# Scatter phase starts adding into partial-sum tables while others are still being cleared: per-table clear semaphores, an unrolled early section, and matching waits

A Trainium2 kernel in raw Bass, reviewed for correctness before it was run.

## The reference

~~~python
import numpy as np
import jax
import jax.numpy as jnp
def _softmax(x, axis=-1):
    return jax.nn.softmax(x, axis=axis)
def _gelu(x):
    return jax.nn.gelu(x, approximate=True)
def _silu(x):
    return jax.nn.silu(x)
def _sigmoid(x):
    return jax.nn.sigmoid(x)
def _layernorm(x, axis=-1, eps=1e-05):
    m = jnp.mean(x, axis=axis, keepdims=True)
    v = jnp.var(x, axis=axis, keepdims=True)
    return (x - m) / jnp.sqrt(v + eps)
def _scatter_add(tgt, idx, src, axis=0):
    return tgt.at[idx].add(src)
def _segment_sum(src, seg, n):
    return jax.ops.segment_sum(src, seg, n)
kernel_name = 'mk_gnn_resnorm_d2_gnn_r8_f06fcd'
def setup_inputs(seed: int=0):
    np.random.seed(seed)
    _w = jnp.asarray
    def _rec_inputs():
        import jax
        import jax.numpy as jnp
        _gk = jax.random.key(seed)
        x = -0.0003713 + 1 * jax.random.normal(jax.random.fold_in(_gk, 1), (12500, 128), jnp.float32)
        _s = jax.random.randint(jax.random.fold_in(_gk, 2), (100000,), 0, 12500, jnp.int32)
        _d = jax.random.randint(jax.random.fold_in(_gk, 3), (100000,), 0, 12500, jnp.int32)
        _loop = jnp.arange(12500, dtype=jnp.int32)
        src = jnp.concatenate([_s, _d, _loop])
        dst = jnp.concatenate([_d, _s, _loop])
        _o = jnp.argsort(dst, stable=True)
        src = src[_o]
        dst = dst[_o]
        edge_attr_128 = -8.16379e-05 + 0.999858 * jax.random.normal(jax.random.fold_in(_gk, 12), (212500, 128), jnp.float32)
        edge_weight = jax.random.uniform(jax.random.fold_in(_gk, 13), (212500,), jnp.float32, 0.0, 1)
        return (x, src, dst, edge_attr_128, edge_weight)
    x, src, dst, edge_attr_128, edge_weight = _rec_inputs()
    def _L0_gnn_setup():
        import jax, jax.numpy as jnp
        import numpy as np
        N_NODES = 12500
        key = jax.random.key(seed)
        k1, k2, k3, k4, k5 = jax.random.split(key, 5)
        E = 400000
        F_IN, F_OUT = (128, 128)
        x = jax.random.normal(k1, (N_NODES, F_IN), dtype=jnp.float32)
        row = jax.random.randint(k2, (E,), 0, N_NODES, dtype=jnp.int32)
        col = jax.random.randint(k3, (E,), 0, N_NODES, dtype=jnp.int32)
        edge_vals = jax.random.uniform(k4, (E,), dtype=jnp.float32)
        limit = float(np.sqrt(6.0 / (F_IN + F_OUT)))
        W = jax.random.uniform(k5, (F_IN, F_OUT), dtype=jnp.float32, minval=-limit, maxval=limit)
        b = jnp.zeros((F_OUT,), dtype=jnp.float32)
        return {'x': x, 'row': row, 'col': col, 'edge_vals': edge_vals, 'W': W, 'b': b}
    _L0_gnn_all = _L0_gnn_setup()
    _L0_gnn_in = {k: v for k, v in _L0_gnn_all.items() if k in ('W', 'b')}
    del _L0_gnn_all
    def _L1_gnn_setup():
        import jax, jax.numpy as jnp
        import numpy as np
        LN_EPS = 1e-05
        N, E, D = (6250, 100000, 128)
        H = 4 * D
        key = jax.random.key(seed)
        ks = jax.random.split(key, 8)
        h = jax.random.normal(ks[0], (N, D), dtype=jnp.float32)
        e_ij = jax.random.normal(ks[1], (E, D), dtype=jnp.float32)
        src = jax.random.randint(ks[2], (E,), 0, N, dtype=jnp.int32)
        dst = jax.random.randint(ks[3], (E,), 0, N, dtype=jnp.int32)
        W1 = jax.random.normal(ks[4], (D, H), dtype=jnp.float32) / np.sqrt(D)
        b1 = jnp.zeros((H,), dtype=jnp.float32)
        W2 = jax.random.normal(ks[5], (H, D), dtype=jnp.float32) / np.sqrt(H)
        b2 = jnp.zeros((D,), dtype=jnp.float32)
        gamma = jnp.ones((D,), dtype=jnp.float32)
        beta = jnp.zeros((D,), dtype=jnp.float32)
        return {'h': h, 'e_ij': e_ij, 'src': src, 'dst': dst, 'W1': W1, 'b1': b1, 'W2': W2, 'b2': b2, 'gamma': gamma, 'beta': beta}
    _L1_gnn_all = _L1_gnn_setup()
    _L1_gnn_in = {k: v for k, v in _L1_gnn_all.items() if k in ('W1', 'b1', 'W2', 'b2', 'gamma', 'beta')}
    del _L1_gnn_all
    return {'x': x, 'src': src, 'dst': dst, 'edge_attr_128': edge_attr_128, 'edge_weight': edge_weight, 'L0_gnn_W': _L0_gnn_in['W'], 'L0_gnn_b': _L0_gnn_in['b'], 'L1_gnn_W1': _L1_gnn_in['W1'], 'L1_gnn_b1': _L1_gnn_in['b1'], 'L1_gnn_W2': _L1_gnn_in['W2'], 'L1_gnn_b2': _L1_gnn_in['b2'], 'L1_gnn_gamma': _L1_gnn_in['gamma'], 'L1_gnn_beta': _L1_gnn_in['beta']}
def reference(x, src, dst, edge_attr_128, edge_weight, L0_gnn_W, L0_gnn_b, L1_gnn_W1, L1_gnn_b1, L1_gnn_W2, L1_gnn_b2, L1_gnn_gamma, L1_gnn_beta):
    import jax
    import jax.numpy as jnp
    def _L0_gnn_ref(x, row, col, edge_vals, W, b):
        import jax, jax.numpy as jnp
        import numpy as np
        N_NODES = 12500
        gathered = edge_vals[:, None] * x[col]
        ax = jax.ops.segment_sum(gathered, row, num_segments=N_NODES)
        return ax @ W + b
    def _L1_gnn_ref(h, e_ij, src, dst, W1, b1, W2, b2, gamma, beta):
        import jax, jax.numpy as jnp
        import numpy as np
        LN_EPS = 1e-05
        N = h.shape[0]
        neigh = jax.ops.segment_sum(h[src], dst, num_segments=N)
        u_edge = jax.ops.segment_sum(e_ij, dst, num_segments=N)
        u = neigh + u_edge
        hid = jax.nn.relu(u @ W1 + b1)
        out = hid @ W2 + b2 + h
        mean = jnp.mean(out, axis=-1, keepdims=True)
        var = jnp.var(out, axis=-1, keepdims=True)
        normed = (out - mean) * jax.lax.rsqrt(var + LN_EPS)
        return normed * gamma + beta
    x = _layernorm(x + _L0_gnn_ref(x, src, dst, edge_weight, L0_gnn_W, L0_gnn_b), axis=-1)
    x = _layernorm(x + _L1_gnn_ref(x, edge_attr_128, src, dst, L1_gnn_W1, L1_gnn_b1, L1_gnn_W2, L1_gnn_b2, L1_gnn_gamma, L1_gnn_beta), axis=-1)
    return x
_drawn_inputs = setup_inputs
def setup_inputs(seed=0):
    import zlib
    import numpy as np
    out = dict(_drawn_inputs(seed))
    spreads = {'L0_gnn_b': (0.0, 0.1),
     'L1_gnn_b1': (0.0, 0.767),
     'L1_gnn_b2': (0.0, 0.537),
     'L1_gnn_gamma': (1.0, 0.2),
     'L1_gnn_beta': (0.0, 0.1)}
    factors = {}
    for name, (base, spread) in spreads.items():
        noise = np.random.default_rng([zlib.crc32(name.encode()), seed]).standard_normal(out[name].shape)
        drawn = base * np.exp(spread * noise) if base else spread * noise
        out[name] = jnp.asarray(drawn.astype(out[name].dtype))
    for name, factor in factors.items():
        out[name] = (out[name] * factor).astype(out[name].dtype)
    return out
~~~

## The kernel before

This version passed the check below.

Parts that the change does not touch are left out, as marked.

~~~python
import concourse.bass as bass
from concourse import mybir
from contextlib import ExitStack
F32 = mybir.dt.float32
I32 = mybir.dt.int32
ALU = mybir.AluOpType
ACT = mybir.ActivationFunctionType
AX = mybir.AxisListType
P = 128
COLS = 8
GROUP = COLS * P
HALF = 4
WIN = 128
TABLES = 4
DEPTH = 4
EPS = 1e-5
class Shapes:
    def __init__(self, x, edge_attr, w1):
        self.nodes, self.feat = x.shape
        self.edges = edge_attr.shape[0]
        self.hidden = w1.shape[1]
        assert self.feat == P and self.hidden % P == 0
        self.groups = 2 * -(-self.edges // (2 * GROUP))
        self.cols = self.groups * COLS
        self.pads = self.groups * GROUP - self.edges
        self.tail = self.edges - (self.groups - 1) * GROUP
        assert 0 < self.tail < GROUP
        self.rows = P * (-(-self.nodes // P) + 1)
        self.zero_repeats = next(n for n in range(10, 0, -1) if self.nodes % n == 0)
        self.spare_len = self.rows - self.nodes
        assert self.spare_len <= self.nodes // self.zero_repeats
        self.chunk = HALF * P
        self.chunks = -(-self.nodes // self.chunk)
        self.lag = self.groups // 2 - HALF * (self.chunks - 1)
        assert self.lag > 0
        assert self.chunks % DEPTH == 1
def allocator(nc, ctx, whole):
    sb = lambda name, shape, dt=F32: ctx.enter_context(nc.sbuf_tensor(name, shape, dt))
    ps = lambda name, shape: ctx.enter_context(nc.psum_tensor(name, shape, F32))
    sem = lambda name: whole.enter_context(nc.semaphore(name))
    return sb, ps, sem
class Kept:
    def __init__(self, nc, ctx, s):
        sb, _, self_sem = allocator(nc, ctx, ctx)
        self.whole = ctx
        self.ident = sb("ident", [P, P])
        self.ones = sb("ones", [P, P])
        self.earlier = sb("earlier", [P, P])
        self.iota = sb("iota", [P, P])
        self.spare = sb("spare", [P, 1])
        self.src_f = sb("src_f", [P, s.cols + 3 * HALF])
        self.dst_f = sb("dst_f", [P, s.cols])
        self.rel = sb("rel", [P, s.cols + 2 * HALF])
        self.weight = sb("weight", [P, s.cols])
        self.base = sb("base", [1, s.groups], I32)
        self.outside = sb("outside", [1, 1], I32)
        self.w = sb("w_sb", [P, P])
        self.b = sb("b_sb", [1, P])
        self.w1 = sb("w1_sb", [P, s.hidden])
        self.b1 = sb("b1_sb", [P, s.hidden // P])
        self.w2 = sb("w2_sb", [P, s.hidden // P, P])
        self.b2 = sb("b2_sb", [1, P])
        self.gamma = sb("gamma_sb", [1, P])
        self.beta = sb("beta_sb", [1, P])
        self.b_all = sb("b_all", [P, P])
        self.gamma_all = sb("gamma_all", [P, P])
        self.beta_all = sb("beta_all", [P, P])
        self.eps = sb("eps_sb", [P, 1])
        self.src_over = sb("src_over", [P, s.cols])
        self.zeros = sb("zeros_sb", [P, s.nodes // s.zero_repeats])
        self.turn = self_sem("turn")
        self.zeros_set = self_sem("zeros_set")
        self.cleared = self_sem("cleared")
def passed(engine, kept):
    engine.sem_inc(kept.turn)
def spare_rows(s, table):
    return table[s.nodes:s.rows, :].rearrange("r f -> (r f)").rearrange("(p c) -> p c", p=P)
def prepare(nc, s, kept, src, dst, weight, w, b, w1, b1, w2, b2, gamma, beta, x1_rows, tables):
    with ExitStack() as ctx:
        sb, ps, sem = allocator(nc, ctx, kept.whole)
        src_i = sb("src_i", [P, s.cols], I32)
        dst_i = sb("dst_i", [P, s.cols], I32)
        base_f = sb("base_f", [1, s.groups])
        under = sb("under", [P, s.cols])
        over = sb("over", [P, s.cols])
        count = sb("count", [P, 1])
        ps_base = ps("ps_base", [P, 512])
        ps_count = ps("ps_count", [P, 512])
        ps_gamma = ps("ps_gamma", [P, 512])
        consts_set = sem("consts_set")
        masks_ready = sem("masks_ready")
        indices_loaded = sem("indices_loaded")
        weights_loaded = sem("weights_loaded")
        rows_zeroed = sem("rows_zeroed")
        floats_ready = sem("floats_ready")
        base_ready = sem("base_ready")
        base_spread = sem("base_spread")
        rel_ready = sem("rel_ready")
        marks_ready = sem("marks_ready")
        marks_joined = sem("marks_joined")
        count_ready = sem("count_ready")
        total_ready = sem("total_ready")
        least_ready = sem("least_ready")
        early_ready = sem("early_ready")
        least = sb("least", [1, s.groups])
        early = sb("early", [1, s.groups])
        early_count = sb("early_count", [1, 1])
        gamma_spread = sem("gamma_spread")
        finished = sem("finished")
        block = ctx.enter_context(nc.Block())
        @block.sync
        def _(sp):
            sp.dma_start(src_i[:], src).then_inc(indices_loaded, 16)
            sp.dma_start(dst_i[:], dst).then_inc(indices_loaded, 16)
            sp.dma_start(kept.weight[:], weight).then_inc(weights_loaded, 16)
            sp.dma_start(kept.w[:], w).then_inc(weights_loaded, 16)
            sp.dma_start(kept.w1[:], w1).then_inc(weights_loaded, 16)
            sp.dma_start(kept.w2[:], w2.rearrange("(j p) f -> p j f", p=P)).then_inc(weights_loaded, 16)
            sp.dma_start(kept.b1[:], b1).then_inc(weights_loaded, 16)
            for row, vector in ((kept.b, b), (kept.b2, b2), (kept.gamma, gamma), (kept.beta, beta)):
                sp.dma_start(row[:], vector).then_inc(weights_loaded, 16)
            sp.wait_ge(weights_loaded, 16 * 9)
        @block.scalar
        def _(act):
            act.wait_ge(kept.zeros_set, 1)
            act.dma_start(spare_rows(s, x1_rows), kept.zeros[:, 0:s.spare_len]).then_inc(rows_zeroed, 16)
            for table in tables:
                nodes = table[0:s.nodes, :].rearrange("r f -> (r f)").rearrange("(p r c) -> p r c", p=P, r=s.zero_repeats)
                act.dma_start(nodes, kept.zeros[:].unsqueeze(1).to_broadcast([P, s.zero_repeats, s.nodes // s.zero_repeats]))\
                   .then_inc(kept.cleared, 16)
            act.wait_ge(rows_zeroed, 16)
        @block.gpsimd
        def _(pool):
            pool.memset(kept.ident[:], 0.0).then_inc(consts_set, 1)
            pool.memset(kept.ones[:], 1.0).then_inc(consts_set, 1)
            pool.memset(kept.eps[:], EPS).then_inc(consts_set, 1)
            pool.wait_ge(consts_set, 3)
            pool.affine_select(out=kept.ident[:], in_=kept.ident[:], compare_op=ALU.not_equal, fill=1.0,
                               base=0, pattern=[[-1, P]], channel_multiplier=1).then_inc(masks_ready, 1)
            pool.affine_select(out=kept.earlier[:], in_=kept.ones[:], compare_op=ALU.is_gt, fill=0.0,
                               base=0, pattern=[[-1, P]], channel_multiplier=1).then_inc(masks_ready, 1)
            pool.iota(kept.iota[:], pattern=[[1, P]], base=0, channel_multiplier=0,
                      allow_small_or_imprecise_dtypes=True).then_inc(masks_ready, 1)
            pool.iota(least[:].rearrange("p (j u) -> p j u", u=2), pattern=[[P, s.groups // 2], [0, 2]],
                      base=P * (1 - s.lag), channel_multiplier=0,
                      allow_small_or_imprecise_dtypes=True).then_inc(least_ready, 1)
            pool.iota(kept.spare[:], pattern=[[1, 1]], base=s.nodes, channel_multiplier=1,
                      allow_small_or_imprecise_dtypes=True).then_inc(masks_ready, 1)
        @block.vector
        def _(dve):
            dve.memset(kept.zeros[:], 0.0).then_inc(kept.zeros_set, 1)
            dve.memset(kept.src_f[:, s.cols:], 0.0).then_inc(floats_ready, 1)
            dve.memset(kept.rel[:, s.cols:], 0.0).then_inc(floats_ready, 1)
            dve.wait_ge(indices_loaded, 32)
            dve.tensor_copy(kept.src_f[:, 0:s.cols], src_i[:]).then_inc(floats_ready, 1)
            dve.tensor_copy(kept.dst_f[:], dst_i[:]).then_inc(floats_ready, 1)
            dve.wait_ge(floats_ready, 4)
# ... lines 158 to 166 left out
            dve.wait_ge(rel_ready, 1)
            dve.tensor_scalar(under[:], kept.rel[:, 0:s.cols], 0.0, None, ALU.is_lt).then_inc(marks_ready, 1)
            dve.tensor_scalar(over[:], kept.rel[:, 0:s.cols], float(WIN - 1), None, ALU.is_gt).then_inc(marks_ready, 1)
            dve.wait_ge(marks_ready, 2)
            dve.tensor_tensor(under[:], under[:], over[:], ALU.add).then_inc(marks_joined, 1)
            dve.wait_ge(marks_joined, 1)
            dve.reduce_sum(count[:], under[:], AX.X).then_inc(count_ready, 1)
# ... lines 174 to 179 left out
            dve.scalar_tensor_tensor(out=kept.outside[:], in0=ps_count[0:1, 0:1], scalar=float(-s.pads),
                                     in1=early_count[:], op0=ALU.add, op1=ALU.add).then_inc(finished, 1)
            dve.wait_ge(gamma_spread, 1)
            dve.tensor_copy(kept.gamma_all[:], ps_gamma[:, 0:P]).then_inc(finished, 1)
            dve.tensor_copy(kept.beta_all[:], ps_gamma[:, P:2 * P]).then_inc(finished, 1)
            dve.tensor_copy(kept.b_all[:], ps_gamma[:, 2 * P:3 * P]).then_inc(finished, 1)
            dve.wait_ge(masks_ready, 4)
            dve.tensor_scalar(kept.src_over[:], kept.src_f[:, 0:s.cols], kept.spare[:], None, ALU.subtract).then_inc(finished, 1)
            dve.wait_ge(finished, 5)
        @block.tensor
# ... lines 190 to 199 left out
def load_edge_group(sp, s, edge_attr, out, g, loaded, lots_loaded):
    if not isinstance(g, int) or g < s.groups - 1:
        rows = edge_attr[bass.ds(g * GROUP, GROUP), :].rearrange("(p k) f -> p (k f)", p=P)
        sp.dma_start(out, rows).then_inc(loaded, 16)
        return
    whole, part = divmod(s.tail, COLS)
# ... lines 206 to 214 left out
    for to, rows in lots:
        sp.dma_start(to, rows).then_inc(lots_loaded, 16)
    sp.wait_ge(lots_loaded, 16 * len(lots))
    sp.sem_inc(loaded, 16)
def general_edges(nc, s, kept, name, rows_from, gather_at, limit, scatter_at, edge_attr, table):
    with ExitStack() as ctx:
        sb, ps, sem = allocator(nc, ctx, kept.whole)
# ... lines 222 to 259 left out
        def _(pool):
            with pool.Fori(0, s.groups) as g:
                for k in range(COLS):
                    n = g * COLS + (k + 1)
                    pool.wait_ge(index_ready, n)
                    passed(pool, kept)
                    pool.indirect_dma_start(rows[:], None, rows_from, bass.IndirectOffsetOnAxis(index[:, 0:1], 0)).then_inc(rows_gathered, 16)
                    pool.wait_ge(target_ready, n)
                    passed(pool, kept)
                    pool.wait_ge(summed_ready, n)
                    passed(pool, kept)
                    pool.indirect_dma_start(table, bass.IndirectOffsetOnAxis(target[:, 0:1], 0), summed[:], None,
                                            compute_op=ALU.add).then_inc(rows_added, 16)
                    pool.wait_ge(rows_added, n * 16)
                    passed(pool, kept)
        @block.vector
        def _(dve):
            with dve.Fori(0, s.groups) as g:
# ... lines 278 to 280 left out
                for k in range(COLS):
                    n = g * COLS + (k + 1)
                    col = bass.ds(g * COLS + k, 1)
                    dve.tensor_scalar(index[:], gather_at[:, col], float(limit), None, ALU.min).then_inc(index_ready, 1)
                    dve.tensor_scalar(to[:], scatter_at[:, col], float(s.nodes), None, ALU.min).then_inc(to_ready, 1)
                    dve.wait_ge(at_spread, n)
                    dve.tensor_scalar(same[:], ps_at[:, 0:P], to[:], None, ALU.is_equal).then_inc(same_ready, 1)
                    dve.wait_ge(same_ready, n)
                    dve.tensor_tensor(repeat[:], same[:], kept.earlier[:], ALU.mult).then_inc(repeat_ready, 1)
# ... lines 290 to 294 left out
                    dve.wait_ge(step_ready, n)
                    dve.tensor_tensor(target[:], step[:], to[:], ALU.add).then_inc(target_ready, 1)
                    dve.wait_ge(rows_gathered, n * 16)
                    if edge_attr is None:
                        dve.tensor_scalar(value[:], rows[:], kept.weight[:, col], None, ALU.mult).then_inc(value_ready, 1)
                    else:
                        dve.tensor_tensor(value[:], rows[:], attr[:, k * P:(k + 1) * P], ALU.add).then_inc(value_ready, 1)
                    dve.wait_ge(rows_added, n * 16)
                    passed(dve, kept)
# ... lines 304 to 319 left out
def scatter_edges(nc, s, kept, x, tables):
    halves = 2 * s.groups
    with ExitStack() as ctx:
# ... lines 323 to 352 left out
        block = ctx.enter_context(nc.Block())
        def steps(engine, one):
            with engine.Fori(0, s.groups // 2) as j:
                for u in range(2):
# ... lines 357 to 359 left out
        def _(sp):
            with sp.Fori(0, s.groups // 2) as j:
                for u in range(2):
                    sp.wait_ge(rows_summed, j * 4 + (2 * u + 2))
                    passed(sp, kept)
                    first = sp.value_load(kept.base[0:1, bass.ds(j * 2 + u, 1)], min_val=0, max_val=s.nodes - WIN)
                    sp.dma_start(window[:, u, :], x[bass.ds(first, WIN), :]).then_inc(window_loaded[u], 16)
        @block.tensor
        def _(pe):
# ... lines 369 to 377 left out
            def one(j, u, h, n):
# ... lines 379 to 385 left out
                if h == 0:
                    pe.wait_ge(window_loaded[u], j * 16 + 16)
                pe.wait_ge(rows_ready, n + 1)
                pe.wait_ge(mixed_ready, n + 1)
                for t in range(HALF):
# ... lines 391 to 396 left out
        def _(dve):
# ... lines 398 to 400 left out
            def one(j, u, h, n):
                q = 2 * u + h
                cols = bass.ds(n * HALF, HALF)
                dve.wait_ge(mix_summed, n + 1)
                for t in range(HALF):
                    col = bass.ds(n * HALF + t, 1)
                    dve.tensor_scalar(hot[:, h, t, :], iota[:], kept.rel[:, col], kept.weight[:, col],
                                      ALU.is_equal, ALU.mult).then_inc(hot_ready, 1)
                dve.wait_ge(at_spread, n + 2)
                for t in range(HALF):
                    dve.scalar_tensor_tensor(out=repeat[:, t, :], in0=ps_at[h][:, t * P:(t + 1) * P],
                                             scalar=kept.src_f[:, bass.ds(n * HALF + t, 1)], in1=kept.earlier[:],
                                             op0=ALU.is_equal, op1=ALU.mult, accum_out=repeats[:, t:t + 1]).then_inc(repeats_ready, 1)
                dve.tensor_tensor(same[:, h], ps_at[h][:].rearrange("p (t e) -> p t e", e=P),
                                  kept.src_f[:, cols].unsqueeze(2).to_broadcast([P, HALF, P]), ALU.is_equal).then_inc(same_ready, 1)
                dve.wait_ge(repeats_ready, n * HALF + HALF)
                dve.scalar_tensor_tensor(out=back[:], in0=repeats[:], scalar=1.0, in1=kept.src_over[:, cols],
                                         op0=ALU.min, op1=ALU.mult).then_inc(back_ready, 1)
                dve.wait_ge(turns, n * HALF + HALF)
                dve.wait_ge(back_ready, n + 1)
                dve.tensor_tensor(target[:, q], kept.src_f[:, cols], back[:], ALU.subtract).then_inc(target_ready, 1)
            steps(dve, one)
        @block.scalar
        def _(act):
            act.sem_inc(rows_ready, 2)
            def take(n, i):
                act.activation(at[:, i, :], kept.src_f[:, bass.ds(n * HALF, HALF)], ACT.Copy).then_inc(at_ready, 1)
            take(0, 0)
            def one(j, u, h, n):
                act.wait_ge(at_spread, n + 1)
                passed(act, kept)
                take(n + 1, 1 - h)
                act.wait_ge(rows_summed, n + 3)
                act.wait_ge(mix_summed, n + 3)
                act.activation(mixed[:, h], ps_mix[h][:].rearrange("p (t e) -> p t e", e=P), ACT.Copy).then_inc(mixed_ready, 1)
                act.wait_ge(rows_summed, n + 5)
                act.wait_ge(turns, n * HALF + HALF)
                act.activation(rows[:, 2 * u + h], ps_rows[h][:].rearrange("p (t f) -> p t f", f=P), ACT.Copy).then_inc(rows_ready, 1)
            steps(act, one)
        @block.gpsimd
        def _(pool):
            pool.sem_inc(turns, 3 * HALF)
            for t in range(TABLES):
                pool.dma_start(spare_rows(s, tables[t]), kept.zeros[:, 0:s.spare_len]).then_inc(added[t], 16)
            pool.wait_ge(kept.cleared, 16 * TABLES)
            def one(j, u, h, n):
                q = 2 * u + h
                pool.wait_ge(rows_ready, n + 3)
                passed(pool, kept)
                pool.wait_ge(target_ready, n + 1)
                passed(pool, kept)
                for t in range(HALF):
                    pool.wait_ge(added[t], n * 16 + 16)
                    pool.sem_inc(turns, 1)
                    pool.indirect_dma_start(tables[t], bass.IndirectOffsetOnAxis(target[:, q, t:t + 1], 0), rows[:, q, t, :],
                                            None, compute_op=ALU.add).then_inc(added[t], 16)
            steps(pool, one)
            for t in range(TABLES):
                pool.wait_ge(added[t], 16 * (halves + 1))
def gather_edges(nc, s, kept, x1_rows, edge_attr, ut, x1_sb, out):
    J = s.hidden // P
    with ExitStack() as ctx:
        sb, ps, sem = allocator(nc, ctx, kept.whole)
        index = sb("r_index", [P, 4, HALF], I32)
        rows = sb("r_rows", [P, 4, HALF, P])
        attr = sb("r_attr", [P, 2, COLS * P])
        hot = sb("r_hot", [P, 4, HALF, WIN])
        ps_sum = [ps(f"r_ps_sum{i}", [P, HALF * P]) for i in range(2)]
        index_ready = sem("r_index_ready")
        rows_gathered = [sem(f"r_rows_gathered{i}") for i in range(4)]
        attr_loaded = [sem(f"r_attr_loaded{i}") for i in range(2)]
        lots_loaded = sem("r_lots_loaded")
        hot_ready = sem("r_hot_ready")
        used = sem("r_used")
        sums_cleared = sem("r_sums_cleared")
        sums_added = sem("r_sums_added")
        hid = sb("r_hid", [P, J, P])
        own_bank = ps("r_own_bank", [P, 4 * P])
        iota, unit = own_bank[:, 0:P], own_bank[:, P:2 * P]
        val = own_bank[:, 2 * P:4 * P].rearrange("p (k f) -> p k f", k=2)
        iota_ready = sem("r_iota_ready")
        y = sb("r_y", [P, P])
        stats = sb("r_stats", [P, 2, 6])
        both = sb("r_both", [P, 2, 2])
        sd = sb("r_sd", [P, 2])
        rsd = sb("r_rsd", [P, 2])
# ... lines 487 to 501 left out
        block = ctx.enter_context(nc.Block())
        def steps(engine, one, beside):
            def pair(j, block):
                for q in range(4):
# ... lines 506 to 527 left out
        def _(pool):
            with pool.Fori(0, s.groups // 2) as j:
                for q in range(4):
# ... lines 531 to 535 left out
                    for t in range(HALF):
                        pool.indirect_dma_start(rows[:, q, t, :], None, x1_rows,
                                                bass.IndirectOffsetOnAxis(index[:, q, t:t + 1], 0)).then_inc(rows_gathered[q], 16)
        @block.tensor
        def _(pe):
# ... lines 541 to 555 left out
            def beside(q, i, first, slot):
                if q == 0:
                    pe.wait_ge(sums_added, 2 * s.lag + 2 + i * 2 if not isinstance(i, int) else s.groups + 2)
                    for j in range(J):
                        done = pe.matmul(ps_hid[:, j * P:(j + 1) * P], kept.w1[:, j * P:(j + 1) * P], ut[:, bass.ds(first, P)],
# ... lines 561 to 569 left out
        def _(act):
            def indices(n, q):
                act.activation(index[:, q, :], kept.src_f[:, bass.ds(n * HALF, HALF)], ACT.Copy).then_inc(index_ready, 1)
            def one(j, u, h, n, beside):
                act.wait_ge(used, n + 4)
# ... lines 575 to 577 left out
            def beside(q, i, first, slot):
# ... lines 579 to 586 left out
                if q == 3:
                    act.wait_ge(y_ready, i + 1)
                    passed(act, kept)
                    if isinstance(i, int):
                        act.wait_ge(y_stored, 16 * i + 16)
                    act.dma_start(out[bass.ds(first, P), :], y[:]).then_inc(y_stored, 16)
            act.sem_inc(y_stored, 16)
            for n in range(3):
# ... lines 595 to 599 left out
        def _(dve):
            dve.sem_inc(sums_added, 2)
            dve.memset(ut[:], 0.0).then_inc(sums_cleared, 1)
            def heat(n, q):
                for t in range(HALF):
                    col = bass.ds(n * HALF + t, 1)
                    dve.tensor_scalar(hot[:, q, t, :], iota, kept.rel[:, col], None, ALU.is_equal).then_inc(hot_ready, 1)
            def one(j, u, h, n, beside):
                dve.wait_ge(used, n + 3)
                heat(n + 2, (2 * u + h + 2) % 4)
                beside()
                if h == 1:
# ... lines 612 to 616 left out
                    passed(dve, kept)
                    dve.tensor_tensor(into, into, ps_sum[u][:, 0:WIN], ALU.add).then_inc(sums_added, 1)
            def moments(k, i):
                dve.wait_ge(val_ready[k], i + 1)
# ... lines 621 to 630 left out
            def beside(q, i, first, slot):
                own = x1_sb[:, bass.ds(slot, 1), :].rearrange("p t f -> p (t f)")
                if q == 2:
                    dve.wait_ge(mlp_ready, i + 1)
                    dve.tensor_tensor(val[:, 0, :], ps_out[:, 0:P], own, ALU.add).then_inc(val_ready[0], 1)
                    moments(0, i)
                if q == 3:
# ... lines 638 to 640 left out
                    dve.wait_ge(scaled, i + 1)
                    dve.tensor_tensor(unit, unit, kept.beta_all[:], ALU.add).then_inc(shifted, 1)
                    dve.wait_ge(shifted, i + 1)
                    dve.tensor_tensor(val[:, 1, :], unit, own, ALU.add).then_inc(val_ready[1], 1)
                    moments(1, i)
                    dve.wait_ge(y_stored, i * 16 + 16)
# ... lines 647 to 654 left out
def first_norm(nc, s, kept, x, x1_sb, tables, x1_rows):
    T = len(tables)
    with ExitStack() as ctx:
# ... lines 658 to 683 left out
        def start(c):
            return last if isinstance(c, int) and c == s.chunks - 1 else c * s.chunk
        def rows(table, c):
            return table[bass.ds(start(c), s.chunk), :].rearrange("(t p) f -> p t f", p=P)
        def each(engine, ahead, one):
# ... lines 689 to 695 left out
        def _(sp):
            def load_parts(c, q):
                for t in range(T):
                    sp.dma_start(part[:, q, t], rows(tables[t], c)).then_inc(part_loaded[q], 16)
            def load_x(c, q):
                sp.dma_start(xin[:, q], rows(x, c)).then_inc(xin_loaded[q], 16)
            def step(c, q):
                if not isinstance(c, int) or c + DEPTH < s.chunks:
# ... lines 704 to 708 left out
                if isinstance(c, int) and c == s.chunks:
                    sp.wait_ge(x1_stored, 16 * (c - 1))
                sp.dma_start(rows(x1_rows, c - 1), x1_sb[:, bass.ds((c - 1) * HALF, HALF), :]).then_inc(x1_stored, 16)
                if not isinstance(c, int) or c + DEPTH - 1 < s.chunks:
                    load_x(c + (DEPTH - 1), (q + DEPTH - 1) % DEPTH)
# ... lines 714 to 718 left out
            if s.chunks > 2 * DEPTH:
                with sp.Fori(1, s.chunks // DEPTH - 1) as j:
                    for q in range(DEPTH):
                        step(j * DEPTH + (q + 1 - DEPTH), (q + 1) % DEPTH)
# ... lines 723 to 726 left out
        def _(pe):
            pe.sem_inc(out_ready, 2)
            def summed(c, q):
                u = q % 2
# ... lines 731 to 733 left out
                        done = pe.matmul(ps_axt[u][:, t * P:(t + 1) * P], part[:, q, k, t, :], kept.ident[:],
                                         start=k == 0, stop=k == T - 1)
                done.then_inc(axt_summed, 1)
            def product(c, q):
                u = q % 2
                pe.wait_ge(axt_ready, c + 1)
                for t in range(HALF):
                    done = pe.matmul(ps_out[u][:, t * P:(t + 1) * P], axt[:, u, t * P:(t + 1) * P], kept.w[:], start=True, stop=True)
                done.then_inc(out_ready, 1)
            each(pe, summed, product)
        @block.scalar
        def _(act):
            def copied(c, q):
                u = q % 2
                act.wait_ge(out_ready, c + 1)
                act.wait_ge(axt_summed, c + 1)
                act.activation(axt[:, u, :], ps_axt[u][:], ACT.Copy).then_inc(axt_ready, 1)
            def rooted(c, q):
                u = q % 2
                act.wait_ge(both_ready, c * HALF + HALF)
                act.activation(sd[:, u, :], both[:, u, :, 1], ACT.Sqrt, bias=kept.eps[:]).then_inc(sd_ready, 1)
            each(act, copied, rooted)
        @block.vector
        def _(dve):
            def moments(c, q):
                u = q % 2
                dve.wait_ge(biased, c + 1)
                if not isinstance(c, int):
                    dve.wait_ge(x1_ready, c * HALF)
                    passed(dve, kept)
                dve.wait_ge(out_ready, c + 3)
                dve.tensor_tensor(h[:, u], ps_out[u][:].rearrange("p (t f) -> p t f", f=P), xin[:, q], ALU.add).then_inc(h_ready, 1)
                dve.wait_ge(h_ready, c + 1)
                passed(dve, kept)
                for t in range(HALF):
                    dve.bn_stats(stats[:, u, t, :], h[:, u, t, :]).then_inc(stats_ready, 1)
                dve.wait_ge(stats_ready, c * HALF + HALF)
                passed(dve, kept)
                for t in range(HALF):
                    dve.bn_aggr(both[:, u, t, :], stats[:, u, t, :]).then_inc(both_ready, 1)
            def normed(c, q):
                u = q % 2
                dve.wait_ge(sd_ready, c + 1)
                dve.reciprocal(rsd[:, u, :], sd[:, u, :]).then_inc(rsd_ready, 1)
                dve.wait_ge(rsd_ready, c + 1)
                passed(dve, kept)
                for t in range(HALF):
                    to = x1_sb[:, bass.ds(c * HALF + t, 1), :].rearrange("p t f -> p (t f)")
                    dve.tensor_scalar(to, h[:, u, t, :], both[:, u, t, 0:1], rsd[:, u, t:t + 1],
                                      ALU.subtract, ALU.mult).then_inc(x1_ready, 1)
            dve.sem_inc(x1_ready, HALF)
            each(dve, moments, normed)
        @block.gpsimd
        def _(pool):
            def add_bias(c, q):
                pool.wait_ge(xin_loaded[q], (c - q) * (16 // DEPTH) + 16)
                passed(pool, kept)
                pool.tensor_tensor(xin[:, q], xin[:, q], kept.b_all[:].unsqueeze(1).to_broadcast([P, HALF, P]), ALU.add).then_inc(biased, 1)
            add_bias(0, 0)
            with pool.Fori(0, s.chunks // DEPTH) as j:
                for q in range(DEPTH):
                    add_bias(j * DEPTH + (q + 1), (q + 1) % DEPTH)
def perceptron(nc, s, kept, ut, x1_sb, out):
    J = s.hidden // P
    with ExitStack() as ctx:
        sb, ps, sem = allocator(nc, ctx, kept.whole)
        hid = sb("hid", [P, J, s.chunk])
# ... lines 801 to 859 left out
        def _(dve):
# ... lines 861 to 874 left out
            def one(c, u):
                own = x1_sb[:, bass.ds(c * HALF, HALF), :]
                dve.wait_ge(mlp_ready, c + 2)
                dve.tensor_tensor(h[:], ps_out[u][:].rearrange("p (t f) -> p t f", f=P), own, ALU.add).then_inc(h_ready, 1)
                dve.wait_ge(h_ready, c + 1)
                passed(dve, kept)
# ... lines 881 to 883 left out
                dve.wait_ge(scaled, c + 1)
                dve.tensor_tensor(g[:], g[:], kept.beta_all[:].unsqueeze(1).to_broadcast([P, HALF, P]), ALU.add).then_inc(shifted, 1)
                dve.wait_ge(shifted, c + 1)
                dve.tensor_tensor(h[:], g[:], own, ALU.add).then_inc(joined, 1)
                dve.wait_ge(joined, c + 1)
                passed(dve, kept)
# ... lines 890 to 909 left out
def transposed_sums(nc, s, kept, u_table, ut):
    with ExitStack() as ctx:
# ... lines 912 to 918 left out
        def start(c):
            return s.nodes - s.chunk if isinstance(c, int) else c * s.chunk
        def each(engine, one):
            with engine.Fori(0, s.chunks - 1) as c:
                one(c)
            one(s.chunks - 1)
        @block.sync
        def _(sp):
            def one(c):
                sp.dma_start(rows[:], u_table[bass.ds(start(c), s.chunk), :].rearrange("(t p) f -> p t f", p=P)).then_inc(rows_loaded, 16)
                sp.wait_ge(copied, c + 1)
                passed(sp, kept)
            each(sp, one)
        @block.tensor
        def _(pe):
            def one(c):
                pe.wait_ge(rows_loaded, c * 16 + 16)
                for t in range(HALF):
                    done = pe.matmul(ps_t[:, t * P:(t + 1) * P], rows[:, t, :], kept.ident[:], start=True, stop=True)
                done.then_inc(turned, 1)
            each(pe, one)
        @block.vector
        def _(dve):
            def one(c):
                dve.wait_ge(turned, c + 1)
                passed(dve, kept)
                dve.tensor_copy(ut[:, bass.ds(start(c), s.chunk)], ps_t[:]).then_inc(copied, 1)
            each(dve, one)
            dve.wait_ge(copied, s.chunks)
def zero_spare_rows(nc, s, kept, tables):
    with ExitStack() as ctx:
        sb, ps, sem = allocator(nc, ctx, kept.whole)
        spare_zeroed = sem("spare_zeroed")
        block = ctx.enter_context(nc.Block())
        @block.sync
        def _(sp):
            for table in tables:
                sp.dma_start(spare_rows(s, table), kept.zeros[:, 0:s.spare_len]).then_inc(spare_zeroed, 16)
            sp.wait_ge(spare_zeroed, 16 * len(tables))
            sp.wait_ge(kept.cleared, 16 * len(tables))
def zero_tables(nc, s, kept, name, tables):
    with ExitStack() as ctx:
        sb, ps, sem = allocator(nc, ctx, kept.whole)
        zeros = sb(f"{name}_zeros", [P, s.rows])
        zeros_set = sem(f"{name}_zeros_set")
        zeroed = sem(f"{name}_zeroed")
        block = ctx.enter_context(nc.Block())
        @block.vector
        def _(dve):
            dve.memset(zeros[:], 0.0).then_inc(zeros_set, 1)
        @block.sync
        def _(sp):
            sp.wait_ge(zeros_set, 1)
            for table in tables:
                sp.dma_start(table.rearrange("(p c) f -> p (c f)", p=P), zeros[:]).then_inc(zeroed, 16)
            sp.wait_ge(zeroed, 16 * len(tables))
def gnn(nc, x, src, dst, edge_attr, weight, w, b, w1, b1, w2, b2, gamma, beta, out):
    s = Shapes(x, edge_attr, w1)
    scratch = lambda name: nc.dram_tensor(name, (s.rows, s.feat), F32, kind="Internal").ap()
    tables = [scratch(f"ax_part{t}") for t in range(TABLES)]
    x1_rows, u_table = scratch("x1_rows"), scratch("u_table")
    with ExitStack() as ctx:
        kept = Kept(nc, ctx, s)
        prepare(nc, s, kept, src, dst, weight, w, b, w1, b1, w2, b2, gamma, beta, x1_rows, tables)
        outside = lambda: nc.values_load(kept.outside[0:1, 0:1], min_val=0, max_val=s.edges)
        with nc.If(outside() > 0):
            zero_spare_rows(nc, s, kept, tables)
            general_edges(nc, s, kept, "g0", x, kept.dst_f, s.nodes - 1, kept.src_f, None, tables[0])
        with nc.Else():
            scatter_edges(nc, s, kept, x, tables)
        x1_sb = ctx.enter_context(nc.sbuf_tensor("x1_sb", [P, s.chunks * HALF, P], F32))
        first_norm(nc, s, kept, x, x1_sb, tables, x1_rows)
        ut = ctx.enter_context(nc.sbuf_tensor("ut", [P, s.nodes], F32))
        with nc.If(outside() > 0):
            zero_tables(nc, s, kept, "z1", [u_table])
            general_edges(nc, s, kept, "g1", x1_rows, kept.src_f, s.nodes, kept.dst_f, edge_attr, u_table)
            transposed_sums(nc, s, kept, u_table, ut)
            perceptron(nc, s, kept, ut, x1_sb, out)
        with nc.Else():
            gather_edges(nc, s, kept, x1_rows, edge_attr, ut, x1_sb, out)
def kernel(**inputs):
# ... lines 1000 to 1024 left out
    aps = [nc.dram_tensor(f"{k}_dram", a.shape, mybir.dt.from_np(a.dtype), kind="ExternalInput").ap()
           for k, a in arrays.items()]
    y = nc.dram_tensor("y_dram", arrays["x"].shape, F32, kind="ExternalOutput").ap()
# ... lines 1028 to 1031 left out
~~~

## The change

The scatter phase used to hold its first accumulating DMA until all four partial-sum tables had been zeroed. The change gives each table its own clear semaphore and unrolls the first eight halves of the gpsimd loop. `early_table` sends the first tiles to table 0 alone, then to two tables, then to three, so that adds overlap the remaining clears. The steady loop then resumes with one tile per table, its `added[t]` thresholds offset by the number of early adds each table received.

~~~diff
--- before.py
+++ after.py
@@ -13,8 +13,15 @@
 WIN = 128
 TABLES = 4
 DEPTH = 4
 EPS = 1e-5
+EARLY = 8
+def early_table(i):
+    for k in range(1, TABLES):
+        if i < 5 * k:
+            return i % k
+        i -= 5 * k
+    return i % TABLES
 class Shapes:
     def __init__(self, x, edge_attr, w1):
         self.nodes, self.feat = x.shape
         self.edges = edge_attr.shape[0]
@@ -69,9 +76,9 @@
         self.src_over = sb("src_over", [P, s.cols])
         self.zeros = sb("zeros_sb", [P, s.nodes // s.zero_repeats])
         self.turn = self_sem("turn")
         self.zeros_set = self_sem("zeros_set")
-        self.cleared = self_sem("cleared")
+        self.cleared = [self_sem(f"cleared{t}") for t in range(TABLES)]
 def passed(engine, kept):
     engine.sem_inc(kept.turn)
 def spare_rows(s, table):
     return table[s.nodes:s.rows, :].rearrange("r f -> (r f)").rearrange("(p c) -> p c", p=P)
@@ -123,12 +130,12 @@
         @block.scalar
         def _(act):
             act.wait_ge(kept.zeros_set, 1)
             act.dma_start(spare_rows(s, x1_rows), kept.zeros[:, 0:s.spare_len]).then_inc(rows_zeroed, 16)
-            for table in tables:
+            for t, table in enumerate(tables):
                 nodes = table[0:s.nodes, :].rearrange("r f -> (r f)").rearrange("(p r c) -> p r c", p=P, r=s.zero_repeats)
                 act.dma_start(nodes, kept.zeros[:].unsqueeze(1).to_broadcast([P, s.zero_repeats, s.nodes // s.zero_repeats]))\
-                   .then_inc(kept.cleared, 16)
+                   .then_inc(kept.cleared[t], 16)
             act.wait_ge(rows_zeroed, 16)
         @block.gpsimd
         def _(pool):
             pool.memset(kept.ident[:], 0.0).then_inc(consts_set, 1)
@@ -441,23 +448,36 @@
         def _(pool):
             pool.sem_inc(turns, 3 * HALF)
             for t in range(TABLES):
                 pool.dma_start(spare_rows(s, tables[t]), kept.zeros[:, 0:s.spare_len]).then_inc(added[t], 16)
-            pool.wait_ge(kept.cleared, 16 * TABLES)
-            def one(j, u, h, n):
-                q = 2 * u + h
+            def add(q, tile, t):
+                pool.indirect_dma_start(tables[t], bass.IndirectOffsetOnAxis(target[:, q, tile:tile + 1], 0), rows[:, q, tile, :],
+                                        None, compute_op=ALU.add).then_inc(added[t], 16)
+            adds = [1] * TABLES
+            for n in range(EARLY):
                 pool.wait_ge(rows_ready, n + 3)
-                passed(pool, kept)
                 pool.wait_ge(target_ready, n + 1)
-                passed(pool, kept)
-                for t in range(HALF):
-                    pool.wait_ge(added[t], n * 16 + 16)
+                for tile in range(HALF):
+                    t = early_table(n * HALF + tile)
+                    if adds[t] == 1:
+                        pool.wait_ge(kept.cleared[t], 16)
+                    pool.wait_ge(added[t], 16 * adds[t])
                     pool.sem_inc(turns, 1)
-                    pool.indirect_dma_start(tables[t], bass.IndirectOffsetOnAxis(target[:, q, t:t + 1], 0), rows[:, q, t, :],
-                                            None, compute_op=ALU.add).then_inc(added[t], 16)
-            steps(pool, one)
+                    add(n % 4, tile, t)
+                    adds[t] += 1
+            with pool.Fori(EARLY // 4, s.groups // 2) as j:
+                for q in range(4):
+                    n = j * 4 + q
+                    pool.wait_ge(rows_ready, n + 3)
+                    passed(pool, kept)
+                    pool.wait_ge(target_ready, n + 1)
+                    passed(pool, kept)
+                    for t in range(TABLES):
+                        pool.wait_ge(added[t], n * 16 + 16 * (adds[t] - EARLY))
+                        pool.sem_inc(turns, 1)
+                        add(q, t, t)
             for t in range(TABLES):
-                pool.wait_ge(added[t], 16 * (halves + 1))
+                pool.wait_ge(added[t], 16 * (halves - EARLY + adds[t]))
 def gather_edges(nc, s, kept, x1_rows, edge_attr, ut, x1_sb, out):
     J = s.hidden // P
     with ExitStack() as ctx:
         sb, ps, sem = allocator(nc, ctx, kept.whole)
@@ -757,9 +777,9 @@
         def _(dve):
             def moments(c, q):
                 u = q % 2
                 dve.wait_ge(biased, c + 1)
-                if not isinstance(c, int):
+                if not isinstance(c, int) or c > 0:
                     dve.wait_ge(x1_ready, c * HALF)
                     passed(dve, kept)
                 dve.wait_ge(out_ready, c + 3)
                 dve.tensor_tensor(h[:, u], ps_out[u][:].rearrange("p (t f) -> p t f", f=P), xin[:, q], ALU.add).then_inc(h_ready, 1)
@@ -954,9 +974,10 @@
         def _(sp):
             for table in tables:
                 sp.dma_start(spare_rows(s, table), kept.zeros[:, 0:s.spare_len]).then_inc(spare_zeroed, 16)
             sp.wait_ge(spare_zeroed, 16 * len(tables))
-            sp.wait_ge(kept.cleared, 16 * len(tables))
+            for t in range(len(tables)):
+                sp.wait_ge(kept.cleared[t], 16)
 def zero_tables(nc, s, kept, name, tables):
     with ExitStack() as ctx:
         sb, ps, sem = allocator(nc, ctx, kept.whole)
         zeros = sb(f"{name}_zeros", [P, s.rows])
~~~

## The check

The check is the build for the chip, then a run in the instruction-level simulator with its race detector on. The run must end, and the outputs must be finite and agree with the reference within bounds. The ways it can end:

A. it passes
B. a data race: two accesses to the same memory (SBUF, PSUM or DRAM) that nothing orders, a PSUM bank conflict among them
C. a semaphore race: a wait that different increments can meet, or an increment or clear that is not ordered with a wait and can change what the wait sees
D. deadlock or hang: instructions wait on each other for ever, whether the build finds the cycle, the simulator stops, or the run times out
E. NaN or inf turns up in an output or on the way
F. wrong values: finite, but they differ from the reference by more than the check allows
G. a read of memory that was never written or still holds another tile's data, or an access out of bounds
H. the build refuses the kernel: no space, an operand or instruction that the hardware rules do not allow, or a check of the builder such as low-precision accumulation
I. the chip stops the program with an error

## The review, before the run

Sizes: 212500 edges give `groups` = 208 and `halves` = 416. `EARLY * HALF` is 32 unrolled tiles, and `Fori(2, 104)` covers halves 8 to 415. Sorted edges at about 17 per node fit the 128-row window, so `scatter_edges` should be the branch taken.

**Early tile-to-table map.**
- Tiles 0–4 go to table 0.
- Tiles 5–14 alternate between tables 0 and 1.
- Tiles 15–29 cycle through tables 0, 1 and 2.
- Tiles 30 and 31 go to tables 0 and 1.

The early adds number 16, 11, 5 and 0, so `adds` ends as [17, 12, 6, 1].

**Clear against first add (least trusted).** Each table's node rows are zeroed by a DMA on the scalar queue, signalled only by `.then_inc(kept.cleared[t], 16)`. The old code waited for all four clears. The new code waits only in the unrolled part, under `if adds[t] == 1: pool.wait_ge(kept.cleared[t], 16)`.

Table 0 gets that wait at tile 0, table 1 at tile 6 and table 2 at tile 17. Table 3 never comes up in 32 tiles, so `cleared[3]` is never waited on in this branch. Its first add is tile 35, in the steady loop at n = 8, t = 3.

The wait there is `added[3] >= 8*16 + 16*(1-8)` = 16. The spare-row DMA alone meets it, and that DMA covers only rows 12500 and up. Nothing else orders the clear: `prepare` ends its scalar stream with `act.wait_ge(rows_zeroed, 16)`, which concerns `x1_rows`. The only other wait on `cleared` is in `zero_spare_rows`, on the other branch.

The Trainium skill's "DMA: Bandwidth & Descriptors" says that only a completion semaphore orders dependent DMAs, and that a write landing inside an accumulate's read-modify-write is lost. The 12500 node rows of `tables[3]` therefore have a plain write and accumulating writes with no order between them. Even if the clear usually finishes during the 35 preceding adds, a detector that follows waits should report it.

**`added[t]` counts: safe.** Early waits are `16 * adds[t]` with one add in flight per table. The steady wait starts at `16 * adds[t]` for n = 8 and rises by 16 per half. The final wait is `16*(408 + adds[t])`: 6800, 6720, 6624 and 6544, equal to the increments issued.

**Reuse of `rows` and `target`: safe.** DVE and ACT wait `turns >= 4n+4`. With the initial 12, this means every tile of half n-3 has passed its `added` wait. Slot n%4 is free only if each tile of half n-4 has a same-table successor by the end of half n-3. The tight cases hold:
- 13→15 and 15→18, in halves 3 and 4;
- 27→30, in halves 6 and 7;
- 28→31, 29→34, 30→32 and 31→33, from half 7 to at latest half 8.

The turn follows the wait in gpsimd order, so the ordering chain is complete.

**Producers: safe.** `rows_ready >= n+3` accounts for the initial 2, and `target_ready >= n+1` is unchanged. The slot `n % 4` equals the old `2*u+h`.

**Deadlock: none found.** The clears depend only on `zeros_set`. Turns advance with each add, and no clear depends on the scatter.

**`first_norm`: safe.** `x1_ready >= 4c` means chunks up to c-2 are normalised. DVE issued those earlier, so the wait can be met for any integer c > 0, and it only adds order.

**General branch: safe.** `zero_spare_rows` waits on all four `cleared[t]`.

**Build and numerics.** There are three more semaphores and no new buffers, and shapes and dtypes are unchanged. Redistributing tiles alters only fp32 summation order, because `first_norm` sums all four tables. No new source of NaN appears.

Chances: A 9%, B 82%, C 3%, D 1%, E 1%, F 2%, G 1%, H 1%, I 0%.

Forecast: B.

## The result

The version failed with a data race.

~~~text
RaceCondition: Single-core race (core 0)
READ(ax_part3) without proper synchronization with prior op WRITE(ax_part3) that updates cleared3 to 16, but this READ only waited on cleared3 >= 0. Both are SDMA packets (numbered per (queue, engine) ring, over the whole run, in the order their producers registered them): prior is packets on HWDGE queue of Activation (qActDynamicHW) engines 0,1,2,3,4,5,6,7,8,9,10,11,12,13,14,15 (#4 on engine 0); current is packet #39 on SWDGE queue 0 (qPoolDynamic) engine 0: different DMA queues, and nothing but a waited semaphore orders packets across queues. Remedy: wait the earlier DMA's semaphore before i [cut]
Prior Instruction I-71 : ACT DMACopy out=[dt.float32@ax_part3_set:[[1250, 1280], [1, 1], [1, 1250]]] in=[dt.float32@zeros_sb_set:[[1250, 128], [0, 10], [1, 1250]]] queue=qActDynamicHW mode=Copy oob_is_err=True cce_op=AluOpType.bypass single_packet=False ant_dge_precooked=False  update:S[cleared3]+=16
Current Instruction I-1470 :  PL DMACopy out=[dt.float32@ax_part3_set:[[128, 12672], [1, 128]]] in=[dt.float32@s_rows_set+384:[[2048, 128], [1, 128]], dt.int32@s_target_set+3:[[16, 128], [1, 1]], R[Pool_last_index_1468]] queue=qPoolDynamic mode=Copy oob_is_err=True cce_op=AluOpType.add single_packet=False ant_dge_precooked=False  update:S[s_added3]+=16
~~~

## The repair

A later version passed the same check. Against the failing version:

~~~diff
--- before.py
+++ after.py
@@ -14,19 +14,19 @@
 TABLES = 4
 DEPTH = 4
 EPS = 1e-5
 EARLY = 8
 def early_table(i):
     for k in range(1, TABLES):
         if i < 5 * k:
             return i % k
         i -= 5 * k
-    return i % TABLES
+    return TABLES - 1 - i % TABLES
 class Shapes:
     def __init__(self, x, edge_attr, w1):
         self.nodes, self.feat = x.shape
         self.edges = edge_attr.shape[0]
         self.hidden = w1.shape[1]
         assert self.feat == P and self.hidden % P == 0
         self.groups = 2 * -(-self.edges // (2 * GROUP))
         self.cols = self.groups * COLS
         self.pads = self.groups * GROUP - self.edges
~~~

## Why

**The fault.** The change split one clear semaphore into four. The old gpsimd stream waited once for all of them with `pool.wait_ge(kept.cleared, 16 * TABLES)`. The new stream waits for a table's clear in one place only, in the unrolled early part: `if adds[t] == 1: pool.wait_ge(kept.cleared[t], 16)`. A table is therefore protected only if `early_table` names it during the 32 early tiles.

**The arithmetic.** The three passes of `early_table` use up 5, 10 and 15 tiles.
- Tiles 0–4 go to table 0, tiles 5–14 to tables 0 and 1, and tiles 15–29 to tables 0, 1 and 2.
- Two tiles remain, 30 and 31. `return i % TABLES` gives them tables 0 and 1, since `i` is 0 and 1 there.
- Table 3 is never named, so `cleared[3]` is never waited on in the scatter branch.

Table 3's first add is tile 35, in the steady loop at n = 8, t = 3. Its wait, `n * 16 + 16 * (adds[t] - EARLY)`, is 128 + 16·(1 − 8) = 16. The spare-row DMA meets that, and it does not touch the cleared rows.

**The tool's message.** It says the same.
- The prior operation is the ACT clear of `ax_part3`. The current one is a Pool accumulate into `ax_part3` that "only waited on cleared3 >= 0". The access reported is a read because an accumulate reads its destination.
- The source `s_rows_set+384` with `s_target_set+3` is slot q = 0, tile 3, which is what n = 8, t = 3 uses.
- Packet #39 fits four spare-row DMAs followed by adds 0 to 34, if the count starts at zero and each DMA puts one packet on engine 0. That numbering is inferred.

**The repair.** One line changes: `return TABLES - 1 - i % TABLES`. Tile 30 now goes to table 3 and tile 31 to table 2. At tile 30 `adds[3]` is 1, so gpsimd waits for `cleared[3]` to reach 16 before that add. Every later add to table 3 follows in the same instruction stream. This is a real ordering wait on the clear's completion, so it cures the fault and does not merely silence the check.

Sending tile 31 to table 2 is not needed for the cure; table 2 already waits at tile 17. The thresholds follow by themselves: `adds` ends as [16, 11, 7, 2], and the steady wait at n = 8 is still `16 * adds[t]`. A separate `pool.wait_ge(kept.cleared[3], 16)` before the `Fori` would serve as well (not run).

**A side effect of the repair.** Tile 27 uses table 0, whose next add is now tile 32, one half later than the turn count alone would want for slot reuse. Tile 31 waits for tile 29's add, which follows tile 27 on the same queue. The Trainium skill's page "DMA: Bandwidth & Descriptors" says that when a later descriptor completes, an earlier one on the same queue of an engine has finished reading. That would free the source slot. The run passed; whether the checker used this ordering is not shown.

**Left as it was.** The `first_norm` condition `or c > 0`, the loop in `zero_spare_rows` and the semaphore split in `prepare` are unchanged by the repair.

**Not settled.** The message printed reports one race, so it does not show whether later reads of table 3, such as those in `first_norm`, would also have been reported. No run gives output values for the failing version.

## On a chip

It could do harm on a chip: a clear of table 3 that lands after an add wipes it, and one that lands inside an add's read-modify-write is lost, so the sums can come out wrong, and the page names no error for it. This rests on the Trainium skill's page "DMA: Bandwidth & Descriptors", which says different queues are ordered only by a completion semaphore and that a plain write inside an accumulate is lost. Whether the clear would in practice finish before tile 35 is not shown.

## The review in hindsight

The review named the right letter and the right place. The deciding step was to list the table of each of the 32 early tiles and then ask which `cleared[t]` was never reached: "Table 3 never comes up in 32 tiles, so `cleared[3]` is never waited on in this branch."

It then worked out the steady wait for tile 35 as 16 and saw that the spare-row DMA alone meets it. It also closed another possible source of order, by reading the end of the scalar stream in `prepare`. The tool's message agrees on the table, the queues and the slot.

One wording outside the fault is too strong. The review said a slot "is free only if each tile of half n-4 has a same-table successor by the end of half n-3". That condition is enough but was not shown to be necessary. The repaired version breaks it for tile 27, whose successor on table 0 is tile 32, and still passed. The condition does hold in the failing version, so the verdict "safe" there was not affected.

## What to carry to other kernels

When one wait that covered several buffers is split into one wait per buffer, list every buffer and find the line where its own wait is executed before its first use. If the wait sits behind a condition in an unrolled section, enumerate the trips: a buffer that the section never visits enters the steady loop unguarded unless another wait covers it. A threshold on another semaphore does not help if it can be met by a different DMA, on another queue and to other rows, whose issuing engine has not waited for the first DMA.
